# Moving the per-sample b2 row bias from GpSimd adds to accumulating GpSimd DMAs over pairs of row tiles, with new completion semaphores and an adjusted Pool schedule

A Trainium2 kernel in raw Bass, reviewed for correctness before it was run.

## The reference

~~~python
import numpy as np
import jax
import jax.numpy as jnp
def _softmax(x, axis=-1):
    return jax.nn.softmax(x, axis=axis)
def _gelu(x):
    return jax.nn.gelu(x, approximate=True)
def _silu(x):
    return jax.nn.silu(x)
def _sigmoid(x):
    return jax.nn.sigmoid(x)
def _layernorm(x, axis=-1, eps=1e-05):
    m = jnp.mean(x, axis=axis, keepdims=True)
    v = jnp.var(x, axis=axis, keepdims=True)
    return (x - m) / jnp.sqrt(v + eps)
def _scatter_add(tgt, idx, src, axis=0):
    return tgt.at[idx].add(src)
def _segment_sum(src, seg, n):
    return jax.ops.segment_sum(src, seg, n)
kernel_name = 'mk_cond_resid_d2_seqx_r2_54c91c'
def setup_inputs(seed: int=0):
    np.random.seed(seed)
    _w = jnp.asarray
    def _rec_inputs():
        import jax
        import jax.numpy as jnp
        _rk = jax.random.key(seed)
        x = -7.109e-05 + 0.9999 * jax.random.normal(jax.random.fold_in(_rk, 1), (8, 1024, 512), jnp.float32)
        _lenS = 1024 - jax.random.randint(jax.random.fold_in(_rk, 7), (8,), 0, max(1, 1024 // 4) + 1, jnp.int32)
        _lenS2 = 1024 - jax.random.randint(jax.random.fold_in(_rk, 8), (8,), 0, max(1, 1024 // 4) + 1, jnp.int32)
        itok_B_0_8 = jax.random.randint(jax.random.fold_in(_rk, 11), (8,), 0, 9, jnp.int32)
        itok_B_0_63 = jax.random.randint(jax.random.fold_in(_rk, 12), (8,), 0, 64, jnp.int32)
        return (x, itok_B_0_8, itok_B_0_63)
    x, itok_B_0_8, itok_B_0_63 = _rec_inputs()
    def _L0_cond_setup():
        import jax, jax.numpy as jnp
        import numpy as np
        LN_EPS = 1e-05
        key = jax.random.key(seed)
        ks = jax.random.split(key, 8)
        B, S, H, A, L = (32, 1024, 512, 128, 10)
        return {'hidden_states': jax.random.normal(ks[0], (B, S, H), dtype=jnp.float32), 'language_ids': jax.random.randint(ks[1], (B,), 0, L, dtype=jnp.int64), 'W1': jax.random.normal(ks[2], (L, H, A), dtype=jnp.float32) * (1.0 / np.sqrt(H)), 'b1': jnp.zeros((L, A), dtype=jnp.float32), 'W2': jax.random.normal(ks[3], (L, A, H), dtype=jnp.float32) * (1.0 / np.sqrt(A)), 'b2': jnp.zeros((L, H), dtype=jnp.float32), 'gamma': jnp.ones((L, H), dtype=jnp.float32), 'beta': jnp.zeros((L, H), dtype=jnp.float32)}
    _L0_cond_all = _L0_cond_setup()
    _L0_cond_in = {k: v for k, v in _L0_cond_all.items() if k in ('W1', 'b1', 'W2', 'b2', 'gamma', 'beta')}
    del _L0_cond_all
    def _L1_cond_setup():
        import jax, jax.numpy as jnp
        import numpy as np
        NUM_CATEGORIES = 64
        INPUT_DIM = 512
        HIDDEN_DIM = 512
        B = 128
        S = 64
        key = jax.random.key(seed)
        kx, kc, kw = jax.random.split(key, 3)
        x = jax.random.normal(kx, (B, S, INPUT_DIM), dtype=jnp.float32)
        cat_ids = jax.random.randint(kc, (B,), 0, NUM_CATEGORIES, dtype=jnp.int32)
        W = 0.02 * jax.random.normal(kw, (NUM_CATEGORIES, INPUT_DIM, HIDDEN_DIM), dtype=jnp.float32)
        b = jnp.zeros((NUM_CATEGORIES, HIDDEN_DIM), dtype=jnp.float32)
        return {'x': x, 'cat_ids': cat_ids, 'W': W, 'b': b}
    _L1_cond_all = _L1_cond_setup()
    _L1_cond_in = {k: v for k, v in _L1_cond_all.items() if k in ('W', 'b')}
    del _L1_cond_all
    return {'x': x, 'itok_B_0_8': itok_B_0_8, 'itok_B_0_63': itok_B_0_63, 'L0_cond_W1': _L0_cond_in['W1'], 'L0_cond_b1': _L0_cond_in['b1'], 'L0_cond_W2': _L0_cond_in['W2'], 'L0_cond_b2': _L0_cond_in['b2'], 'L0_cond_gamma': _L0_cond_in['gamma'], 'L0_cond_beta': _L0_cond_in['beta'], 'L1_cond_W': _L1_cond_in['W'], 'L1_cond_b': _L1_cond_in['b']}
def reference(x, itok_B_0_8, itok_B_0_63, L0_cond_W1, L0_cond_b1, L0_cond_W2, L0_cond_b2, L0_cond_gamma, L0_cond_beta, L1_cond_W, L1_cond_b):
    import jax
    import jax.numpy as jnp
    def _L0_cond_ref(hidden_states, language_ids, W1, b1, W2, b2, gamma, beta):
        import jax, jax.numpy as jnp
        import numpy as np
        LN_EPS = 1e-05
        w1 = W1[language_ids]
        w2 = W2[language_ids]
        h = jnp.einsum('bsh,bha->bsa', hidden_states, w1) + b1[language_ids][:, None, :]
        h = jax.nn.relu(h)
        adapted = jnp.einsum('bsa,bah->bsh', h, w2) + b2[language_ids][:, None, :]
        x = hidden_states + adapted
        mean = jnp.mean(x, axis=-1, keepdims=True)
        var = jnp.mean(jnp.square(x - mean), axis=-1, keepdims=True)
        normed = (x - mean) * jax.lax.rsqrt(var + LN_EPS)
        return normed * gamma[language_ids][:, None, :] + beta[language_ids][:, None, :]
    def _L1_cond_ref(x, cat_ids, W, b):
        import jax, jax.numpy as jnp
        import numpy as np
        NUM_CATEGORIES = 64
        INPUT_DIM = 512
        HIDDEN_DIM = 512
        B = 128
        S = 64
        selected_W = W[cat_ids]
        selected_b = b[cat_ids]
        out = jnp.einsum('bsd,bdh->bsh', x, selected_W) + selected_b[:, None, :]
        return out
    x = x + _L0_cond_ref(x, itok_B_0_8, L0_cond_W1, L0_cond_b1, L0_cond_W2, L0_cond_b2, L0_cond_gamma, L0_cond_beta)
    x = x + _L1_cond_ref(x, itok_B_0_63, L1_cond_W, L1_cond_b)
    return x
_drawn_inputs = setup_inputs
def setup_inputs(seed=0):
    import zlib
    import numpy as np
    out = dict(_drawn_inputs(seed))
    spreads = {'L0_cond_b1': (0.0, 0.1),
     'L0_cond_b2': (0.0, 0.1),
     'L0_cond_gamma': (1.0, 0.2),
     'L0_cond_beta': (0.0, 0.1),
     'L1_cond_b': (0.0, 0.1)}
    factors = {}
    for name, (base, spread) in spreads.items():
        noise = np.random.default_rng([zlib.crc32(name.encode()), seed]).standard_normal(out[name].shape)
        drawn = base * np.exp(spread * noise) if base else spread * noise
        out[name] = jnp.asarray(drawn.astype(out[name].dtype))
    for name, factor in factors.items():
        out[name] = (out[name] * factor).astype(out[name].dtype)
    return out
~~~

## The kernel before

This version passed the check below.

~~~python
from contextlib import ExitStack
import concourse.bass as bass
from concourse import mybir
P = 128
def cond_resid_kernel(nc, x_rows, x_cols, l0_ids, l1_ids, w1_all, w2_all, b2_all, b1_cols,
                      ln_cols, w_all, b_cols, out_cols):
    f32, f32r, i32 = mybir.dt.float32, mybir.dt.float32r, mybir.dt.int32
    ALU = mybir.AluOpType
    ACT = mybir.ActivationFunctionType
    ds = bass.ds
    SAMPLES = l0_ids.shape[1]
    D = x_rows.shape[1]
    A = w1_all.shape[1]
    KC = D // P
    BLOCK = KC
    NB = BLOCK * P
    TILES = x_rows.shape[0] // P
    PER = TILES // SAMPLES
    BLOCKS = TILES // BLOCK
    assert A == P and NB == 512 and D == 512 and PER == 2 * BLOCK
    EPS = 1e-05
    LOAD_COLS, LOAD_ROWS = 10, 6
    XHI, XLO, UP = 7, 6, 5
    BIAS_ROWS = 3
    DOWN = 0
    NORM = -1
    OUT = -7
    FINISH = -8
    LAST = TILES - 1 - FINISH
    PLAIN_UP, PLAIN_DOWN = 2 * PER, PER
    OPEN = 11
    WARM_UPS = 20
    def there(i):
        return 0 <= i < TILES
    def w_part(s):
        m, part = s // PER, s % PER - (3 if s // PER == 0 else 2)
        return m, part if 0 <= m < SAMPLES and -1 <= part < KC else None
    def turned(s):
        first = {1: s - 5, 2: s - 4}.get(s % BLOCK, -1)
        return (first, first + 1) if there(first) else ()
    with ExitStack() as ctx:
        def sb(name, shape, dt=f32):
            return ctx.enter_context(nc.sbuf_tensor(name, shape, dt))
        def ps(name):
            return ctx.enter_context(nc.psum_tensor(name, [P, 512], f32))
        def sem(name):
            return ctx.enter_context(nc.semaphore(name))
        XC, XR, WR, OS = 16, 8, 8, 4
        xT = sb("xT", [P, XC, NB])
        xrow = sb("xrow", [P, XR, D])
        xT_hi = sb("xT_hi", [P, KC, NB], f32r)
        xT_lo = sb("xT_lo", [P, KC, NB], f32r)
        hT = sb("hT", [P, 2, NB])
        hT_hi = sb("hT_hi", [P, 2, NB], f32r)
        hT_lo = sb("hT_lo", [P, 2, NB], f32r)
        y = sb("y", [P, WR, D])
        x1T_hi = sb("x1T_hi", [P, WR, NB], f32r)
        x1T_lo = sb("x1T_lo", [P, WR, NB], f32r)
        out_sb = sb("out_sb", [P, OS, NB])
        w1 = sb("w1", [P, 2, KC, A])
        w2 = sb("w2", [P, 2, D])
        w = sb("w", [P, KC, D])
        w1_hi = sb("w1_hi", [P, 2, KC, A], f32r)
        w1_lo = sb("w1_lo", [P, 2, KC, A], f32r)
        w2_hi = sb("w2_hi", [P, 2, D], f32r)
        w2_lo = sb("w2_lo", [P, 2, D], f32r)
        w_hi = sb("w_hi", [P, 2, KC, D], f32r)
        w_lo = sb("w_lo", [P, 2, KC, D], f32r)
        b2_rows = sb("b2_rows", [P, 2, D])
        b1 = sb("b1", [P, SAMPLES])
        gamma_beta = sb("gamma_beta", [P, SAMPLES, 2 * KC])
        b = sb("b", [P, SAMPLES, KC])
        ident = sb("ident", [P, P])
        ids0 = sb("ids0", [1, SAMPLES], i32)
        ids1 = sb("ids1", [1, SAMPLES], i32)
        eps = sb("eps", [P, 1])
        table = sb("table", [P, 1])
        stats = sb("stats", [P, WR, 6])
        mean_var = sb("mean_var", [P, WR, 2])
        std = sb("std", [P, WR])
        neg_half_var = sb("neg_half_var", [P, WR])
        rstd0 = sb("rstd0", [P, WR])
        newton = sb("newton", [P, WR])
        rstd = sb("rstd", [P, WR])
        shift = sb("shift", [P, WR])
        h_ps = [ps(f"h_ps{k}") for k in range(2)]
        down_ps = [ps(f"down_ps{k}") for k in range(2)]
        turn_ps = [ps(f"turn_ps{k}") for k in range(2)]
        out_ps = [ps(f"out_ps{k}") for k in range(2)]
        first_cols_in = [sem(f"first_cols_in{k}") for k in range(KC)]
        cols_in = [sem(f"cols_in{k}") for k in range(XC // 2)]
        rows_in = [sem(f"rows_in{k}") for k in range(XR // 2)]
        stored = [sem(f"stored{k}") for k in range(OS)]
        ids0_in, ids1_in = sem("ids0_in"), sem("ids1_in")
        w_in = sem("w_in")
        w1_in = [sem(f"w1_in{k}") for k in range(2)]
        w2_in = [sem(f"w2_in{k}") for k in range(2)]
        b2_in = [sem(f"b2_in{k}") for k in range(2)]
        b1_in = [sem(f"b1_in{m}") for m in range(SAMPLES)]
        gamma_beta_in = [sem(f"gamma_beta_in{m}") for m in range(SAMPLES)]
        b_in = [sem(f"b_in{m}") for m in range(SAMPLES)]
        up_done, down_done, turn_done, out_done = (sem(n) for n in ("up_done", "down_done", "turn_done", "out_done"))
        xhi_done, xlo_done = sem("xhi_done"), sem("xlo_done")
        relu_done, hhi_done, hlo_done = sem("relu_done"), sem("hhi_done"), sem("hlo_done")
        rowbias_done, y_done = sem("rowbias_done"), sem("y_done")
        stats_done, mean_var_done, std_done, rstd0_done, newton_done, rstd_done, shift_done, norm_done = (
            sem(n) for n in ("stats_done", "mean_var_done", "std_done", "rstd0_done", "newton_done", "rstd_done",
                             "shift_done", "norm_done"))
        merge_done, x1hi_done, x1lo_done, final_done = (
            sem(n) for n in ("merge_done", "x1hi_done", "x1lo_done", "final_done"))
        w1hi_done, w1lo_done, w2hi_done, w2lo_done, diag_done, whi_done, wlo_done = (
            sem(n) for n in ("w1hi_done", "w1lo_done", "w2hi_done", "w2lo_done", "diag_done", "whi_done", "wlo_done"))
        ident_zero, ident_done, eps_done = (sem(n) for n in ("ident_zero", "ident_done", "eps_done"))
        def wait_cols(engine, i):
            if i < KC:
                engine.wait_ge(first_cols_in[i], 16)
            else:
                pair, slots = i // 2, XC // 2
                before = 0 if pair % slots < KC // 2 else 1
                engine.wait_ge(cols_in[pair % slots], 16 * (pair // slots + before))
        block = ctx.enter_context(nc.Block())
        @block.sync
        def _(sp):
            row0 = {0: sp.value_load(l0_ids[0:1, 0:1], min_val=0, max_val=w1_all.shape[0] // D - 1)}
            row1 = {}
            def l0_row(m, rows):
                if m not in row0:
                    if m == 1:
                        sp.wait_ge(ids0_in, 16)
                    row0[m] = sp.value_load(ids0[0:1, m:m + 1], min_val=0, max_val=w1_all.shape[0] // D - 1)
                return sp.snap(row0[m] * rows)
            def l1_row(m, rows):
                if m not in row1:
                    if m == 0:
                        sp.wait_ge(ids1_in, 16)
                    row1[m] = sp.value_load(ids1[0:1, m:m + 1], min_val=0, max_val=w_all.shape[0] // D - 1)
                return sp.snap(row1[m] * rows)
            def load_w1(m):
                row = l0_row(m, D)
                if 2 <= m < 4:
                    sp.wait_ge(up_done, PER * (m - 1))
                if m >= 4:
                    sp.wait_ge(w1lo_done, m - 3)
                sp.dma_start(w1[:, m % 2], w1_all[ds(row, D), :].rearrange("(k p) a -> p k a", p=P)).then_inc(w1_in[m % 2], 16)
            def load_w2(m):
                row = l0_row(m, A)
                if m == 2:
                    sp.wait_ge(down_done, PER)
                if m >= 3:
                    sp.wait_ge(w2lo_done, m - 2)
                sp.dma_start(w2[:, m % 2], w2_all[ds(row, A), :]).then_inc(w2_in[m % 2], 16)
            def load_w(m):
                row = l1_row(m, D)
                if m >= 1:
                    sp.wait_ge(wlo_done, KC * m)
                sp.dma_start(w[:], w_all[ds(row, D), :].rearrange("(k p) n -> p k n", p=P)).then_inc(w_in, 16)
            def load_b1(m):
                row = l0_row(m, P)
                sp.dma_start(b1[:, m:m + 1], b1_cols[ds(row, P), :]).then_inc(b1_in[m], 16)
            def load_b2(m):
                row = l0_row(m, 1)
                if m >= 2:
                    sp.wait_ge(rowbias_done, PER * (m - 1))
                sp.dma_start(b2_rows[:, m % 2, :], b2_all[ds(row, 1), :].to_broadcast([P, D])
                             ).then_inc(b2_in[m % 2], 16)
            def load_gamma_beta(m):
                row = l0_row(m, P)
                sp.dma_start(gamma_beta[:, m, :], ln_cols[ds(row, P), :]).then_inc(gamma_beta_in[m], 16)
            def load_b(m):
                row = l1_row(m, P)
                sp.dma_start(b[:, m, :], b_cols[ds(row, P), :]).then_inc(b_in[m], 16)
            def load_first_cols(k):
                sp.dma_start(xT[:, k, :], x_cols[k * P:(k + 1) * P, 0:NB]).then_inc(first_cols_in[k], 16)
            def load_cols(i):
                m, half, k = i // PER, (i // BLOCK) % 2, i % KC
                if i >= XC:
                    sp.wait_ge(merge_done, i + 2 - XC)
                sp.dma_start(xT[:, i % XC:i % XC + 2, :],
                             x_cols[m * D + k * P:m * D + (k + 2) * P, half * NB:(half + 1) * NB]
                             .rearrange("(c p) n -> p c n", p=P)).then_inc(cols_in[i // 2 % (XC // 2)], 16)
            def load_rows(i):
                if i >= XR:
                    sp.wait_ge(y_done, i + 2 - XR)
                sp.dma_start(xrow[:, i % XR:i % XR + 2, :],
                             x_rows[i * P:(i + 2) * P, :].rearrange("(t p) d -> p t d", p=P)
                             ).then_inc(rows_in[i // 2 % (XR // 2)], 16)
            def store(i):
                m, half, k = i // PER, (i // BLOCK) % 2, i % KC
                sp.wait_ge(final_done, i + 1)
                sp.dma_start(out_cols[m * D + k * P:m * D + (k + 1) * P, half * NB:(half + 1) * NB],
                             out_sb[:, i % OS, :]).then_inc(stored[i % OS], 16)
            def opening():
                load_w1(0)
                load_first_cols(2)
                load_first_cols(3)
                load_w2(0)
                load_b1(0)
                load_rows(0)
                load_b2(0)
                load_cols(4)
                load_rows(2)
                load_cols(6)
                load_rows(4)
                load_w(0)
                load_gamma_beta(0)
                load_w1(1)
                load_cols(8)
                load_rows(6)
                load_cols(10)
                load_b1(1)
                load_w2(1)
                load_b2(1)
                load_cols(12)
                load_cols(14)
                load_rows(8)
                load_b(0)
                load_gamma_beta(1)
                load_w1(2)
            def step(s):
                if s % 2 == 0 and XC <= s + LOAD_COLS < TILES:
                    load_cols(s + LOAD_COLS)
                if (s + 12) % PER == 0 and 3 <= (s + 12) // PER < SAMPLES:
                    load_w1((s + 12) // PER)
                if (s + 9) % PER == 0 and 2 <= (s + 9) // PER < SAMPLES:
                    load_w2((s + 9) // PER)
                    load_b1((s + 9) // PER)
                if (s + 8) % PER == 0 and 2 <= (s + 8) // PER < SAMPLES:
                    load_b2((s + 8) // PER)
                if (s + 3) % PER == 0 and 2 <= (s + 3) // PER < SAMPLES:
                    load_gamma_beta((s + 3) // PER)
                if s % 2 == 0 and there(s + LOAD_ROWS):
                    load_rows(s + LOAD_ROWS)
                if (s + 1) % PER == 0 and 1 <= (s + 1) // PER < SAMPLES:
                    load_w((s + 1) // PER)
                if s % PER == 2 and PER <= s < TILES:
                    load_b(s // PER)
                if there(s + FINISH):
                    store(s + FINISH)
            opening()
            for s in range(4, LAST + 1):
                step(s)
            for k in range(OS):
                sp.wait_ge(stored[k], 16 * (TILES // OS))
        @block.scalar
        def _(act):
            def x_hi(i):
                wait_cols(act, i)
                if i >= PLAIN_UP + KC:
                    act.wait_ge(up_done, i - KC + 1)
                nc.scalar.copy(xT_hi[:, i % KC, :], xT[:, i % XC, :]).then_inc(xhi_done, 1)
            def w1_high(m):
                act.wait_ge(w1_in[m % 2], 16 * (m // 2 + 1))
                if m >= 4:
                    act.wait_ge(up_done, PER * (m - 1))
                nc.scalar.copy(w1_hi[:, m % 2], w1[:, m % 2]).then_inc(w1hi_done, 1)
            def w2_high(m):
                act.wait_ge(w2_in[m % 2], 16 * (m // 2 + 1))
                if m >= 3:
                    act.wait_ge(down_done, PER * (m - 1))
                nc.scalar.copy(w2_hi[:, m % 2], w2[:, m % 2]).then_inc(w2hi_done, 1)
            def w_high(m, k):
                act.wait_ge(diag_done, m + 1)
                if m >= 2:
                    act.wait_ge(out_done, PER * (m - 1))
                nc.scalar.copy(w_hi[:, m % 2, k], w[:, k]).then_inc(whi_done, 1)
            def relu(blk):
                m = blk // 2
                act.wait_ge(up_done, BLOCK * (blk + 1))
                if blk % 2 == 0:
                    act.wait_ge(b1_in[m], 16)
                if 2 <= blk < 4:
                    act.wait_ge(down_done, BLOCK * (blk - 1))
                if blk >= 4:
                    act.wait_ge(hlo_done, blk - 3)
                nc.scalar.activation(hT[:, blk % 2, :], h_ps[blk % 2][:], ACT.Relu, bias=b1[:, m:m + 1]
                                     ).then_inc(relu_done, 1)
            def h_high(blk):
                act.wait_ge(relu_done, blk + 1)
                if blk >= 4:
                    act.wait_ge(down_done, BLOCK * (blk - 1))
                nc.scalar.copy(hT_hi[:, blk % 2, :], hT[:, blk % 2, :]).then_inc(hhi_done, 1)
            def standard(i):
                r = i % WR
                act.wait_ge(mean_var_done, i + 1)
                nc.scalar.activation(std[:, r:r + 1], mean_var[:, r, 1:2], ACT.Sqrt, bias=eps[:]
                                     ).then_inc(std_done, 1)
            def normalise(i):
                r = slice(i % WR, i % WR + 1)
                act.wait_ge(shift_done, i + 1)
                nc.scalar.activation(y[:, i % WR, :], y[:, i % WR, :], ACT.Identity, bias=shift[:, r],
                                     scale=rstd[:, r]).then_inc(norm_done, 1)
            def x1_high(i):
                beta = KC + i % KC
                act.wait_ge(merge_done, i + 1)
                if i >= WR:
                    act.wait_ge(out_done, BLOCK * (i // BLOCK - 1))
                nc.scalar.activation(x1T_hi[:, i % WR, :], turn_ps[i % 2][:], ACT.Identity,
                                     bias=gamma_beta[:, i // PER, beta:beta + 1]).then_inc(x1hi_done, 1)
            def finish(i):
                act.wait_ge(out_done, i + 1)
                if i % PER == 0:
                    act.wait_ge(b_in[i // PER], 16)
                if i >= OS:
                    act.wait_ge(stored[i % OS], 16 * (i // OS))
                nc.scalar.activation(out_sb[:, i % OS, :], out_ps[i % 2][:], ACT.Identity,
                                     bias=b[:, i // PER, i % KC:i % KC + 1]).then_inc(final_done, 1)
            def opening():
                for k in range(2):
                    nc.scalar.dma_start(xT[:, k, :], x_cols[k * P:(k + 1) * P, 0:NB]).then_inc(first_cols_in[k], 16)
                nc.scalar.dma_start(ids0[:], l0_ids).then_inc(ids0_in, 16)
                nc.scalar.dma_start(ids1[:], l1_ids).then_inc(ids1_in, 16)
                act.wait_ge(eps_done, 1)
                nc.scalar.activation(table[:], eps[:], ACT.Sqrt)
                relu(0)
                standard(0)
                standard(1)
                normalise(0)
                standard(2)
                relu(1)
                normalise(1)
                standard(3)
                w_high(0, 0)
                normalise(2)
                normalise(3)
                w_high(0, 1)
                standard(4)
                w_high(0, 2)
                standard(5)
                w_high(0, 3)
                normalise(4)
                x1_high(0)
                x1_high(1)
                relu(2)
                h_high(2)
                x1_high(2)
                x1_high(3)
                normalise(5)
                standard(6)
                w2_high(1)
                standard(7)
                normalise(6)
                normalise(7)
                finish(0)
                standard(8)
                w1_high(2)
                x_hi(16)
                x1_high(4)
                x1_high(5)
                normalise(8)
                finish(1)
                x_hi(17)
                w_high(1, 0)
                standard(9)
                x1_high(6)
                x1_high(7)
                relu(3)
                h_high(3)
                finish(2)
                normalise(9)
                standard(10)
            def step(s):
                for i in turned(s):
                    x1_high(i)
                if there(s + FINISH):
                    finish(s + FINISH)
                if (s + UP) % BLOCK == BLOCK - 1 and there(s + UP):
                    relu((s + UP) // BLOCK)
                if there(s + XHI):
                    x_hi(s + XHI)
                if (s + UP) % BLOCK == BLOCK - 1 and there(s + UP):
                    h_high((s + UP) // BLOCK)
                if there(s + NORM):
                    normalise(s + NORM)
                m, part = s // PER, s % PER
                if part == 0 and m + 1 < SAMPLES:
                    w1_high(m + 1)
                if part == 4 and m + 1 < SAMPLES:
                    w2_high(m + 1)
                m, k = w_part(s)
                if k is not None and k >= 0:
                    w_high(m, k)
                if there(s + DOWN):
                    standard(s + DOWN)
            opening()
            for s in range(OPEN, LAST + 1):
                step(s)
        @block.vector
        def _(dve):
            nc.vector.memset(eps[:], EPS).then_inc(eps_done, 1)
            def add_rows(i):
                dve.wait_ge(down_done, i + 1)
                dve.wait_ge(rowbias_done, i + 1)
                if i >= WR:
                    dve.wait_ge(turn_done, BLOCK * (i // BLOCK - 1))
                nc.vector.tensor_tensor(y[:, i % WR, :], down_ps[i % 2][:], xrow[:, i % XR, :], ALU.add
                                        ).then_inc(y_done, 1)
            def statistics(i):
                dve.wait_ge(y_done, i + 1)
                nc.vector.bn_stats(stats[:, i % WR, :], y[:, i % WR, :]).then_inc(stats_done, 1)
            def mean_variance(i):
                dve.wait_ge(stats_done, i + 1)
                nc.vector.bn_aggr(mean_var[:, i % WR, :], stats[:, i % WR, :]).then_inc(mean_var_done, 1)
            def rstd_start(i):
                r = slice(i % WR, i % WR + 1)
                dve.wait_ge(std_done, i + 1)
                nc.vector.tensor_scalar(neg_half_var[:, r], mean_var[:, i % WR, 1:2], -0.5, -0.5 * EPS,
                                        ALU.mult, ALU.add)
                nc.vector.reciprocal(rstd0[:, r], std[:, r]).then_inc(rstd0_done, 1)
            def rstd_newton(i):
                r = slice(i % WR, i % WR + 1)
                dve.wait_ge(rstd0_done, i + 1)
                nc.vector.tensor_scalar(newton[:, r], neg_half_var[:, r], rstd0[:, r], rstd0[:, r],
                                        ALU.mult, ALU.mult).then_inc(newton_done, 1)
            def rstd_end(i):
                r = slice(i % WR, i % WR + 1)
                dve.wait_ge(newton_done, i + 1)
                nc.vector.tensor_scalar(rstd[:, r], newton[:, r], 1.5, rstd0[:, r], ALU.add, ALU.mult
                                        ).then_inc(rstd_done, 1)
            def mean_shift(i):
                r = slice(i % WR, i % WR + 1)
                dve.wait_ge(rstd_done, i + 1)
                nc.vector.tensor_scalar(shift[:, r], mean_var[:, i % WR, 0:1], rstd[:, r], -1.0,
                                        ALU.mult, ALU.mult).then_inc(shift_done, 1)
            def merge(i):
                gamma = i % KC
                dve.wait_ge(turn_done, i + 1)
                if i % PER == 0:
                    dve.wait_ge(gamma_beta_in[i // PER], 16)
                nc.vector.scalar_tensor_tensor(turn_ps[i % 2][:], turn_ps[i % 2][:],
                                               gamma_beta[:, i // PER, gamma:gamma + 1],
                                               xT[:, i % XC, :], ALU.mult, ALU.add).then_inc(merge_done, 1)
            def x1_low(i):
                beta = KC + i % KC
                dve.wait_ge(x1hi_done, i + 1)
                nc.vector.scalar_tensor_tensor(x1T_lo[:, i % WR, :], turn_ps[i % 2][:],
                                               gamma_beta[:, i // PER, beta:beta + 1],
                                               x1T_hi[:, i % WR, :].bitcast(f32),
                                               ALU.add, ALU.subtract).then_inc(x1lo_done, 1)
            def opening():
                add_rows(0)
                statistics(0)
                mean_variance(0)
                add_rows(1)
                for i in range(2, 5):
                    rstd_start(i - 2)
                    statistics(i - 1)
                    rstd_newton(i - 2)
                    mean_variance(i - 1)
                    rstd_end(i - 2)
                    add_rows(i)
                    mean_shift(i - 2)
                rstd_start(3)
                rstd_newton(3)
                statistics(4)
                rstd_end(3)
                mean_shift(3)
                mean_variance(4)
                add_rows(5)
                statistics(5)
                rstd_start(4)
                rstd_newton(4)
                mean_variance(5)
                rstd_end(4)
                add_rows(6)
                mean_shift(4)
                rstd_start(5)
                merge(0)
                rstd_newton(5)
                merge(1)
                rstd_end(5)
                x1_low(0)
                x1_low(1)
                mean_shift(5)
                add_rows(7)
                merge(2)
                merge(3)
                x1_low(2)
                x1_low(3)
                statistics(6)
                mean_variance(6)
                statistics(7)
                rstd_start(6)
                rstd_newton(6)
                mean_variance(7)
                rstd_end(6)
                rstd_start(7)
                rstd_newton(7)
                mean_shift(6)
                rstd_end(7)
                mean_shift(7)
                add_rows(8)
                statistics(8)
                mean_variance(8)
                merge(4)
                merge(5)
                rstd_start(8)
                rstd_newton(8)
                x1_low(4)
                rstd_end(8)
                x1_low(5)
                mean_shift(8)
                add_rows(9)
                statistics(9)
                merge(6)
                mean_variance(9)
                merge(7)
                x1_low(6)
                x1_low(7)
                rstd_start(9)
                rstd_newton(9)
                add_rows(10)
                rstd_end(9)
                statistics(10)
                mean_shift(9)
                mean_variance(10)
            def step(s):
                tiles = turned(s)
                if tiles:
                    for i in tiles:
                        merge(i)
                    if there(s + NORM):
                        rstd_start(s + NORM)
                        rstd_newton(s + NORM)
                    if there(s + DOWN):
                        add_rows(s + DOWN)
                    if there(s + NORM):
                        rstd_end(s + NORM)
                    for i in tiles:
                        x1_low(i)
                    if there(s + NORM):
                        mean_shift(s + NORM)
                    if there(s + DOWN):
                        statistics(s + DOWN)
                    if there(s + DOWN):
                        mean_variance(s + DOWN)
                    return
                if there(s + DOWN) and s % BLOCK != 0:
                    add_rows(s + DOWN)
                if there(s + NORM):
                    rstd_start(s + NORM)
                    rstd_newton(s + NORM)
                if there(s + NORM):
                    rstd_end(s + NORM)
                    mean_shift(s + NORM)
                if there(s + DOWN) and s % BLOCK == 0:
                    add_rows(s + DOWN)
                if there(s + DOWN):
                    statistics(s + DOWN)
                    mean_variance(s + DOWN)
            opening()
            for s in range(OPEN, LAST + 1):
                step(s)
        @block.gpsimd
        def _(pool):
            nc.gpsimd.memset(ident[:], 0.0).then_inc(ident_zero, 1)
            pool.wait_ge(ident_zero, 1)
            nc.gpsimd.affine_select(out=ident[:], in_=ident[:], compare_op=ALU.not_equal, fill=1.0, base=0,
                                    pattern=[[-1, P]], channel_multiplier=1).then_inc(ident_done, 1)
            def bias_rows(i):
                m = i // PER
                pool.wait_ge(rows_in[i // 2 % (XR // 2)], 16 * (i // XR + 1))
                if i % PER == 0:
                    pool.wait_ge(b2_in[m % 2], 16 * (m // 2 + 1))
                nc.gpsimd.tensor_tensor(xrow[:, i % XR, :], xrow[:, i % XR, :], b2_rows[:, m % 2, :],
                                        ALU.add).then_inc(rowbias_done, 1)
            def x_lo(i):
                pool.wait_ge(xhi_done, i - PLAIN_UP + 1)
                nc.gpsimd.tensor_tensor(xT_lo[:, i % KC, :], xT[:, i % XC, :],
                                        xT_hi[:, i % KC, :].bitcast(f32), ALU.subtract).then_inc(xlo_done, 1)
            def h_low(blk):
                pool.wait_ge(hhi_done, blk - 1)
                nc.gpsimd.tensor_tensor(hT_lo[:, blk % 2, :], hT[:, blk % 2, :],
                                        hT_hi[:, blk % 2, :].bitcast(f32), ALU.subtract).then_inc(hlo_done, 1)
            def w1_low(m):
                pool.wait_ge(w1hi_done, m - 1)
                nc.gpsimd.tensor_tensor(w1_lo[:, m % 2], w1[:, m % 2], w1_hi[:, m % 2].bitcast(f32),
                                        ALU.subtract).then_inc(w1lo_done, 1)
            def w2_low(m):
                pool.wait_ge(w2hi_done, m)
                nc.gpsimd.tensor_tensor(w2_lo[:, m % 2], w2[:, m % 2], w2_hi[:, m % 2].bitcast(f32),
                                        ALU.subtract).then_inc(w2lo_done, 1)
            def w_diagonal(m):
                pool.wait_ge(w_in, 16 * (m + 1))
                diagonal = w[:].rearrange("p k (j c) -> p (k j) c", c=P)[:, 0:KC * KC:KC + 1, :]
                nc.gpsimd.tensor_tensor(diagonal, diagonal, ident[:].unsqueeze(1).to_broadcast([P, KC, P]),
                                        ALU.add).then_inc(diag_done, 1)
            def w_low(m, k):
                pool.wait_ge(whi_done, KC * m + k + 1)
                nc.gpsimd.tensor_tensor(w_lo[:, m % 2, k], w[:, k], w_hi[:, m % 2, k].bitcast(f32),
                                        ALU.subtract).then_inc(wlo_done, 1)
            def opening():
                for i in range(6):
                    bias_rows(i)
                w_diagonal(0)
                w_low(0, 0)
                bias_rows(6)
                w_low(0, 1)
                bias_rows(7)
                w_low(0, 2)
                w_low(0, 3)
                h_low(2)
                w2_low(1)
                bias_rows(8)
                bias_rows(9)
                w1_low(2)
                x_lo(16)
                bias_rows(10)
                w_diagonal(1)
                w_low(1, 0)
                bias_rows(11)
                h_low(3)
                bias_rows(12)
                x_lo(17)
                bias_rows(13)
            def step(s):
                if OPEN + XLO < s + XLO < TILES:
                    x_lo(s + XLO)
                if there(s + BIAS_ROWS):
                    bias_rows(s + BIAS_ROWS)
                if (s + UP) % BLOCK == BLOCK - 1 and there(s + UP):
                    h_low((s + UP) // BLOCK)
                m, part = s // PER, s % PER
                if part == 0 and m + 1 < SAMPLES:
                    w1_low(m + 1)
                if part == 4 and m + 1 < SAMPLES:
                    w2_low(m + 1)
                m, k = w_part(s)
                if k == -1:
                    w_diagonal(m)
                elif k is not None:
                    w_low(m, k)
            pool.wait_ge(ident_done, 1)
            opening()
            for s in range(OPEN, TILES):
                step(s)
        @block.tensor
        def _(pe):
            def product(out, terms, first=True, last=True):
                for n, (lhsT, rhs) in enumerate(terms):
                    mm = nc.tensor.matmul(out, lhsT, rhs, start=first and n == 0,
                                          stop=last and n == len(terms) - 1)
                return mm
            def up(i):
                k, blk, m = i % KC, i // BLOCK, i // PER
                if i < PLAIN_UP:
                    wait_cols(pe, i)
                    if i % PER == 0:
                        pe.wait_ge(w1_in[m], 16)
                else:
                    pe.wait_ge(xlo_done, i - PLAIN_UP + 1)
                    if i % PER == 0:
                        pe.wait_ge(w1lo_done, m - 1)
                if k == 0 and blk >= 2:
                    pe.wait_ge(relu_done, blk - 1)
                if i < PLAIN_UP:
                    terms = [(w1[:, m, k], xT[:, i % XC, :])]
                else:
                    hi, lo = w1_hi[:, m % 2, k], w1_lo[:, m % 2, k]
                    terms = [(hi, xT_hi[:, k]), (lo, xT_hi[:, k]), (hi, xT_lo[:, k])]
                product(h_ps[blk % 2][:], terms, first=k == 0, last=k == KC - 1).then_inc(up_done, 1)
            def down(i):
                blk, m = i // BLOCK, i // PER
                rows = slice((i % BLOCK) * P, (i % BLOCK + 1) * P)
                if i < PLAIN_DOWN:
                    if i % BLOCK == 0:
                        pe.wait_ge(relu_done, blk + 1)
                    if i == 0:
                        pe.wait_ge(w2_in[0], 16)
                else:
                    if i % BLOCK == 0:
                        pe.wait_ge(hlo_done, blk - 1)
                    if i % PER == 0:
                        pe.wait_ge(w2lo_done, m)
                if i >= 2:
                    pe.wait_ge(y_done, i - 1)
                if i < PLAIN_DOWN:
                    terms = [(hT[:, blk % 2, rows], w2[:, 0, :])]
                else:
                    hi, lo = hT_hi[:, blk % 2, rows], hT_lo[:, blk % 2, rows]
                    terms = [(hi, w2_hi[:, m % 2]), (hi, w2_lo[:, m % 2]), (lo, w2_hi[:, m % 2])]
                product(down_ps[i % 2][:], terms).then_inc(down_done, 1)
            def turn(i):
                k, blk = i % KC, i // BLOCK
                if k == 0:
                    pe.wait_ge(norm_done, BLOCK * (blk + 1))
                if i >= 2 and i % 2 == 0:
                    pe.wait_ge(x1lo_done, i)
                for t in range(BLOCK):
                    mm = nc.tensor.transpose(turn_ps[i % 2][:, t * P:(t + 1) * P],
                                             y[:, (blk * BLOCK + t) % WR, k * P:(k + 1) * P], ident[:])
                mm.then_inc(turn_done, 1)
            def out(i):
                j, blk, m = i % KC, i // BLOCK, i // PER
                if i % PER == 0:
                    pe.wait_ge(wlo_done, KC * (m + 1))
                if j == 0:
                    pe.wait_ge(x1lo_done, BLOCK * (blk + 1))
                if i >= 2:
                    pe.wait_ge(final_done, i - 1)
                cols = slice(j * P, (j + 1) * P)
                terms = []
                for k in range(KC):
                    hi, lo = w_hi[:, m % 2, k, cols], w_lo[:, m % 2, k, cols]
                    x1 = (blk * BLOCK + k) % WR
                    terms += [(hi, x1T_hi[:, x1]), (lo, x1T_hi[:, x1]), (hi, x1T_lo[:, x1])]
                product(out_ps[i % 2][:], terms).then_inc(out_done, 1)
            def opening():
                for i in range(BLOCK):
                    up(i)
                down(0)
                down(1)
                up(4)
                up(5)
                down(2)
                down(3)
                up(6)
                up(7)
                down(4)
                down(5)
                up(8)
                down(6)
                up(9)
                turn(0)
                turn(1)
                up(10)
                up(11)
                down(7)
                turn(2)
                turn(3)
                up(12)
                out(0)
                up(13)
                down(8)
                out(1)
                turn(4)
                turn(5)
                up(14)
                down(9)
                out(2)
                turn(6)
                turn(7)
                up(15)
                out(3)
                down(10)
            def step(s):
                for i in turned(s):
                    turn(i)
                if there(s + DOWN):
                    down(s + DOWN)
                if there(s + UP):
                    up(s + UP)
                if there(s + OUT):
                    out(s + OUT)
            pe.wait_ge(ident_done, 1)
            for _ in range(WARM_UPS):
                nc.tensor.matmul(turn_ps[0][:, :P], ident[:], ident[:], start=True, stop=True)
            opening()
            for s in range(OPEN, TILES - OUT):
                step(s)
def kernel(x, itok_B_0_8, itok_B_0_63, L0_cond_W1, L0_cond_b1, L0_cond_W2, L0_cond_b2, L0_cond_gamma,
           L0_cond_beta, L1_cond_W, L1_cond_b):
    import numpy as np
    import concourse.bacc as bacc
    from concourse.bass_utils import run_bass_kernel_spmd
    x, W1, W2, W = (np.asarray(a) for a in (x, L0_cond_W1, L0_cond_W2, L1_cond_W))
    S, R, D = x.shape
    def columns(a):
        a = np.asarray(a)
        return a.reshape(a.shape[0], -1, P).transpose(0, 2, 1).reshape(a.shape[0] * P, -1)
    arrays = {
        "x_rows": x.reshape(S * R, D),
        "x_cols": x.transpose(0, 2, 1).reshape(S * D, R),
        "l0_ids": np.asarray(itok_B_0_8).reshape(1, S),
        "l1_ids": np.asarray(itok_B_0_63).reshape(1, S),
        "w1_all": W1.reshape(-1, W1.shape[-1]),
        "w2_all": W2.reshape(-1, D),
        "b2_all": np.asarray(L0_cond_b2),
        "b1_cols": columns(L0_cond_b1),
        "ln_cols": np.concatenate([columns(L0_cond_gamma), columns(L0_cond_beta)], axis=1),
        "w_all": W.reshape(-1, D),
        "b_cols": columns(L1_cond_b),
    }
    arrays = {n: np.ascontiguousarray(a) for n, a in arrays.items()}
    nc = bacc.Bacc("TRN2", target_bir_lowering=False, num_devices=1)
    args = [nc.dram_tensor(n, a.shape, mybir.dt.from_np(a.dtype), kind="ExternalInput").ap()
            for n, a in arrays.items()]
    out = nc.dram_tensor("out_cols", (S * D, R), mybir.dt.float32, kind="ExternalOutput").ap()
    cond_resid_kernel(nc, *args, out)
    r = run_bass_kernel_spmd(nc, [arrays], core_ids=[0])
    got = r.results[0]["out_cols"]
    return np.ascontiguousarray(got.reshape(S, D, R).transpose(0, 2, 1))
~~~

## The change

The change takes the addition of `b2` to the row tiles off the GpSimd compute path. The first eight tiles keep the `tensor_tensor` add. From tile 8 on, one accumulating DMA per pair of tiles adds the broadcast `b2_rows` slice into two `xrow` slots. Four `biased` semaphores, one per pair slot, tell the vector engine when a pair is ready, and `BIAS_ROWS` grows to 4 so that even steps issue whole pairs further ahead. `load_b2` now waits on `y_done`, because Pool no longer counts every row in `rowbias_done`.

~~~diff
--- before.py
+++ after.py
@@ -20,16 +20,17 @@
     assert A == P and NB == 512 and D == 512 and PER == 2 * BLOCK
     EPS = 1e-05
     LOAD_COLS, LOAD_ROWS = 10, 6
     XHI, XLO, UP = 7, 6, 5
-    BIAS_ROWS = 3
+    BIAS_ROWS = 4
     DOWN = 0
     NORM = -1
     OUT = -7
     FINISH = -8
     LAST = TILES - 1 - FINISH
     PLAIN_UP, PLAIN_DOWN = 2 * PER, PER
     OPEN = 11
+    POOL_BIAS = 8
     WARM_UPS = 20
     def there(i):
         return 0 <= i < TILES
     def w_part(s):
@@ -89,8 +90,9 @@
         out_ps = [ps(f"out_ps{k}") for k in range(2)]
         first_cols_in = [sem(f"first_cols_in{k}") for k in range(KC)]
         cols_in = [sem(f"cols_in{k}") for k in range(XC // 2)]
         rows_in = [sem(f"rows_in{k}") for k in range(XR // 2)]
+        biased = [sem(f"biased{k}") for k in range(XR // 2)]
         stored = [sem(f"stored{k}") for k in range(OS)]
         ids0_in, ids1_in = sem("ids0_in"), sem("ids1_in")
         w_in = sem("w_in")
         w1_in = [sem(f"w1_in{k}") for k in range(2)]
@@ -159,9 +161,9 @@
                 sp.dma_start(b1[:, m:m + 1], b1_cols[ds(row, P), :]).then_inc(b1_in[m], 16)
             def load_b2(m):
                 row = l0_row(m, 1)
                 if m >= 2:
-                    sp.wait_ge(rowbias_done, PER * (m - 1))
+                    sp.wait_ge(y_done, PER * (m - 1))
                 sp.dma_start(b2_rows[:, m % 2, :], b2_all[ds(row, 1), :].to_broadcast([P, D])
                              ).then_inc(b2_in[m % 2], 16)
             def load_gamma_beta(m):
                 row = l0_row(m, P)
@@ -388,9 +390,13 @@
         def _(dve):
             nc.vector.memset(eps[:], EPS).then_inc(eps_done, 1)
             def add_rows(i):
                 dve.wait_ge(down_done, i + 1)
-                dve.wait_ge(rowbias_done, i + 1)
+                if i < POOL_BIAS:
+                    dve.wait_ge(rowbias_done, i + 1)
+                else:
+                    pair, slots = i // 2, XR // 2
+                    dve.wait_ge(biased[pair % slots], 16 * (pair // slots))
                 if i >= WR:
                     dve.wait_ge(turn_done, BLOCK * (i // BLOCK - 1))
                 nc.vector.tensor_tensor(y[:, i % WR, :], down_ps[i % 2][:], xrow[:, i % XR, :], ALU.add
                                         ).then_inc(y_done, 1)
@@ -562,8 +568,16 @@
                 if i % PER == 0:
                     pool.wait_ge(b2_in[m % 2], 16 * (m // 2 + 1))
                 nc.gpsimd.tensor_tensor(xrow[:, i % XR, :], xrow[:, i % XR, :], b2_rows[:, m % 2, :],
                                         ALU.add).then_inc(rowbias_done, 1)
+            def bias_pair(i):
+                m = i // PER
+                pool.wait_ge(rows_in[i // 2 % (XR // 2)], 16 * (i // XR + 1))
+                if i % PER == 0:
+                    pool.wait_ge(b2_in[m % 2], 16 * (m // 2 + 1))
+                nc.gpsimd.dma_start(xrow[:, i % XR:i % XR + 2, :],
+                                    b2_rows[:, m % 2, :].unsqueeze(1).to_broadcast([P, 2, D]),
+                                    accum_op=ALU.add).then_inc(biased[i // 2 % (XR // 2)], 16)
             def x_lo(i):
                 pool.wait_ge(xhi_done, i - PLAIN_UP + 1)
                 nc.gpsimd.tensor_tensor(xT_lo[:, i % KC, :], xT[:, i % XC, :],
                                         xT_hi[:, i % KC, :].bitcast(f32), ALU.subtract).then_inc(xlo_done, 1)
@@ -599,25 +613,22 @@
                 w_low(0, 2)
                 w_low(0, 3)
                 h_low(2)
                 w2_low(1)
-                bias_rows(8)
-                bias_rows(9)
+                bias_pair(8)
                 w1_low(2)
                 x_lo(16)
-                bias_rows(10)
+                bias_pair(10)
                 w_diagonal(1)
                 w_low(1, 0)
-                bias_rows(11)
                 h_low(3)
-                bias_rows(12)
+                bias_pair(12)
                 x_lo(17)
-                bias_rows(13)
             def step(s):
                 if OPEN + XLO < s + XLO < TILES:
                     x_lo(s + XLO)
-                if there(s + BIAS_ROWS):
-                    bias_rows(s + BIAS_ROWS)
+                if there(s + BIAS_ROWS) and (s + BIAS_ROWS) % 2 == 0:
+                    bias_pair(s + BIAS_ROWS)
                 if (s + UP) % BLOCK == BLOCK - 1 and there(s + UP):
                     h_low((s + UP) // BLOCK)
                 m, part = s // PER, s % PER
                 if part == 0 and m + 1 < SAMPLES:
~~~

## The check

The check is the build for the chip, then a run in the instruction-level simulator with its race detector on. The run must end, and the outputs must be finite and agree with the reference within bounds. The ways it can end:

A. it passes
B. a data race: two accesses to the same memory (SBUF, PSUM or DRAM) that nothing orders, a PSUM bank conflict among them
C. a semaphore race: a wait that different increments can meet, or an increment or clear that is not ordered with a wait and can change what the wait sees
D. deadlock or hang: instructions wait on each other for ever, whether the build finds the cycle, the simulator stops, or the run times out
E. NaN or inf turns up in an output or on the way
F. wrong values: finite, but they differ from the reference by more than the check allows
G. a read of memory that was never written or still holds another tile's data, or an access out of bounds
H. the build refuses the kernel: no space, an operand or instruction that the hardware rules do not allow, or a check of the builder such as low-precision accumulation
I. the chip stops the program with an error

## The review, before the run

Constants: TILES = 64, PER = 8, BLOCK = 4, XR = 8, so `xrow` has four pair slots. OPEN = 11 and POOL_BIAS = 8.

**Coverage of pairs (least trusted).** `add_rows(i)` needs a DMA for every even i from 8 to 62.
- The opening issues `bias_pair(8)`, `bias_pair(10)` and `bias_pair(12)`, which cover rows 8 to 13.
- The loop is `for s in range(OPEN, TILES)` with the guard `(s + BIAS_ROWS) % 2 == 0`.
- At s = 11 the index is 15, which is odd and skipped. At s = 12 it is 16.
- Pair 14 would need s = 10, which the loop never visits, and the opening does not contain it.
- In the old version BIAS_ROWS was 3, so s = 11 gave row 14 and the opening ended at 13. That hand-over was exact; the new one leaves a hole.

**What the hole does.** Pair 14 has index 7 and slot 3.
- `add_rows(14)` runs `dve.wait_ge(biased[pair % slots], 16 * (pair // slots))`, which is `biased[3] >= 16`.
- Pair 3 (rows 6, 7) went through `bias_rows`, so it adds nothing to `biased[3]`. The first increment that exists comes from `bias_pair(22)`.
- `bias_pair(22)` waits for `rows_in[3] >= 48`, that is, loads 6, 14 and 22.
- `load_rows(22)` waits for `y_done >= 22 + 2 - 8 = 16`, which needs `add_rows(14)` and `add_rows(15)`.
- `y_done` stops at 14. DVE waits on Pool's DMA, Pool waits on SP's load, and SP waits on DVE.

A late increment cannot rescue the wait and let wrong values through, because the cycle closes first. DVE stops in step 14 after `merge(10)`, `merge(11)` and the start of rstd for tile 13. The other engines then drain into their own waits.

**Can something fail earlier?**
- *xrow, load against accumulate:* `bias_pair(8)` waits for `rows_in[0] >= 32`, the second load of the slot. The same formula holds for 10 and 12. Safe.
- *xrow, accumulate against DVE read:* DVE waits for the full 16 on the pair's own semaphore. Safe.
- *xrow, reuse:* `load_rows` waits on `y_done`, and DVE raises that only after seeing `biased`. Safe.
- *Shared `biased` semaphore:* the next DMA on a slot needs a load that waits on `y_done`, so two DMAs of one slot are never in flight together. Counts of 16, 32 and up are unambiguous.
- *b2_rows:* `load_b2(m)` waits for `y_done >= PER*(m-1)`. Every bias read of sample m-2 finished before those row adds, through `rowbias_done` or `biased`. Ordered transitively. Pool's `b2_in` wait at i = 8 and 16 still stands, since those are multiples of PER.
- *rowbias_done:* eight increments; only `add_rows(0..7)` wait on it, up to 8. Consistent.
- *DMA form:* fp32 to fp32, issued from GpSimd. The Trainium skill's page on DMA bandwidth and descriptors ties accumulation to the software descriptor path and allows a repeated source. The destination `xrow[:, i % XR:i % XR + 2, :]` names each element once, and both sides are [128, 2, 512]. Even i keeps the two slots inside the ring.
- *Space:* large SBUF tensors total about 200 KiB per partition and the small ones add about 1 KiB, under the roughly 208 KiB given by the skill's SBUF page. About 90 semaphores are used out of the 256 on the core, of which some are reserved.
- *PSUM:* no bank use changed.
- *Numerics:* an fp32 add in either form; a missing bias would only show as wrong values if the run got past tile 14.

The only remaining alternative is a builder refusal of the accumulating SBUF-to-SBUF DMA with a zero-step source, for which no rule was found.

Chances: A 1%, B 2%, C 1%, D 92%, E 0%, F 1%, G 0%, H 2%, I 1%.

Forecast: D

## The result

The version deadlocked.

~~~text
DeadlockException: Deadlock detected!
simulate(): machine quiescent with 8 timeline(s) still parked — deadlock:
  core 0 I-2063: parked on SemWait { wait: SyncWait { sync_type: semaphore, id: 119, ant_name: Some("biased3"), wait_mode: sem_ge_imm, wait_value: Some(16), wait_reg: None }, receive_overhead_ns: 11 }
  core 0 I-304: parked on SemWait { wait: SyncWait { sync_type: semaphore, id: 179, ant_name: Some("final_done"), wait_mode: sem_ge_imm, wait_value: Some(8), wait_reg: None }, receive_overhead_ns: 0 }
  core 0 I-3215: parked on SemWait { wait: SyncWait { sync_type: semaphore, id: 161, ant_name: Some("xhi_done"), wait_mode: sem_ge_imm, wait_value: Some(7), wait_reg: None }, receive_overhead_ns: 35 }
  core 0 I-3217: parked on DeviceAcquire { device: Engine { engine: Pool, component: WAIT_STAGE }, role: OTHER, parts: DeviceParts { mask: 65535, mode: 0 } }
  core 0 I-3746: parked on SemWait { wait: SyncWait { sync_type: semaphore, id: 178, ant_name: Some("x1lo_done"), wait_mode: sem_ge_imm, wait_value: Some(12), wait_reg: None }, receive_overhead_ns: 12 }
  core 0 I-953: parked on SemWait { wait: SyncWait { sync_type: semaphore, id: 174, ant_name: Some("shift_done"), wait_mode: sem_ge_imm, wait_value: Some(14), wait_reg: None }, receive_overhead_ns: 8 }
  core 0 I-955: parked on DeviceAcquire { device: Engine { engine: Activation, component: WAIT_STAGE }, role: OTHER, parts: DeviceParts { mask: 65535, mode: 0 } }
  core 0 I-957: parked on DeviceAcquire { device: Engine { engine: Activation, component: WAIT_STAGE }, role: OTHER, parts: DeviceParts { mask: 65535, mode: 0 } }
  Core 0: PL waits for ACT, ACT waits for DVE, DVE waits for PL.
  Core 0: PL is stuck at I-3215 (TensorTensor, kernel.py:582): xhi_done (Sem161) is 6 and must be >= 7. ACT I-961 (TensorCopy, kernel.py:252) would add 1, but comes 5 instructions after I-953, where ACT is stuck; 41 more instructions would add to it.
  Core 0: ACT is stuck at I-953 (Activation, kernel.py:292): shift_done (Sem174) is 13 and must be >= 14. DVE I-2072 (TensorScalarPtr, kernel.py:428) would add 1, but comes 5 instructions after I-2063, where DVE is stuck; 50 more instructions would add to it.
  Core 0: DVE is stuck at I-2063 (EventSemaphore, just before kernel.py:401): biased3 (Sem119) is 0 and must be >= 16. PL I-3227 (DMACopy, kernel.py:577) would add 16, but comes 6 instructions after I-3215, where PL is stuck; 5 more instructions would add to it.
[cut]
~~~

## The repair

A later version passed the same check. Against the failing version:

~~~diff
--- before.py
+++ after.py
@@ -623,6 +623,7 @@
                 h_low(3)
                 bias_pair(12)
                 x_lo(17)
+                bias_pair(14)
             def step(s):
                 if OPEN + XLO < s + XLO < TILES:
                     x_lo(s + XLO)
~~~

## Why

**The fault.** One pair of row tiles is never biased. The opening issues `bias_pair(8)`, `bias_pair(10)` and `bias_pair(12)`, which cover rows 8 to 13. The Pool loop is `for s in range(OPEN, TILES)` with `OPEN = 11`. Its guard is `if there(s + BIAS_ROWS) and (s + BIAS_ROWS) % 2 == 0:` with `BIAS_ROWS = 4`.

At s = 11 the index is 15, which is odd and skipped. At s = 12 it is 16. Index 14 would need s = 10, which the loop never visits. The old code joined exactly: its opening ended at row 13, and s = 11 with an offset of 3 gave row 14.

**How the message comes about.** Tile 14 is in pair 7, so `add_rows(14)` waits for `biased[3]` to reach 16 * (7 // 4) = 16. Rows 6 and 7 went through `bias_rows`, which does not touch `biased`. The first increment of `biased[3]` in the code is `bias_pair(22)`. After it only 30, 38, 46, 54 and 62 follow, which matches the tool's "5 more instructions would add to it."

The three engines then stand as follows in code order:

- **DVE, step 14.** `turned(14)` is (10, 11). The branch runs both merges, then `rstd_start(13)` and `rstd_newton(13)`, then parks in `add_rows(14)`. `mean_shift(13)` stands later in the same branch, so `shift_done` stays at 13.
- **ACT, step 14.** `x_hi(21)` comes before `normalise(13)`, so `xhi_done` reaches 6 (tiles 16 to 21). `normalise(13)` needs `shift_done` >= 14 and parks. `x_hi(22)` belongs to step 15.
- **Pool, step 16.** `x_lo(22)` needs `xhi_done` >= 22 - 16 + 1 = 7 and parks. `bias_pair(22)` belongs to step 18.

So DVE waits for Pool's `bias_pair(22)`, which stands behind `x_lo(22)`. That waits for ACT's `x_hi(22)`, which stands behind `normalise(13)`. That waits for DVE's `mean_shift(13)`, which stands behind `add_rows(14)`. This is the cycle the tool prints.

Two other parked engines follow from it. SP waits in `store(7)` for `final_done` >= 8, and `finish(7)` is in ACT's step 15. PE waits in `out(8)` for `x1lo_done` >= 12, but DVE had only finished `x1_low` up to tile 9.

The missing increment could not have been made up later. `add_rows(62)` needs 16 * (31 // 4) = 112 on `biased[3]`, and six DMAs supply 96.

**The repair.** The single added line `bias_pair(14)` ends the opening. It waits for `rows_in[3]` >= 32, and the load of rows 14 and 15 has as its own wait eight row adds (`y_done` >= 8). Its completion brings `biased[3]` to 16, which frees `add_rows(14)` and `add_rows(15)`. It also puts every later count on that semaphore back in step: pair 22 gives 32, up to pair 62 at 112.

It is a cure and does not merely silence the check. Lowering the wait would have let DVE read rows 14 and 15 without `b2`; the added DMA performs the missing addition as well as the missing increment. The repair changes nothing else, so the accumulating DMA, the `y_done` wait in `load_b2` and the offset of 4 all stand in the version that passed.

## On a chip

The fault would hang a chip too: engines whose semaphore waits cannot be met stay parked, and the execute would end in a timeout (not run). This rests on the order of the waits in the code and on the Trainium skill's page on debugging hangs, which names an unsatisfiable set of semaphore waits as a cause.

## The review in hindsight

The review was right in cause and letter. The deciding step was listing which even indices the opening and the loop issue: "Pair 14 would need s = 10, which the loop never visits, and the opening does not contain it." It then matched that to `biased[3] >= 16` and named `bias_pair(22)` as the first increment. It also placed DVE correctly, after the merges of 10 and 11 and the start of rstd for tile 13.

The one flaw is the path of the cycle: "DVE waits on Pool's DMA, Pool waits on SP's load, and SP waits on DVE." Those dependences are real, since `load_rows(22)` needs `y_done` >= 16, but neither end was reached. Pool parks in step 16 at `x_lo(22)`, before `bias_pair(22)` in step 18. SP parks in step 15 at `store(7)`, before `load_rows(22)` in step 16. Walking Pool's steps from 14 to 18, and then ACT's steps 14 and 15, would have shown that the cycle closes through ACT's `normalise(13)`.

## What to carry to other kernels

When a hand-written opening hands over to a steady loop, and the look-ahead offset or the stride changes, list every index that each side issues and check that the union has no gap. A larger look-ahead moves the loop's first index up: here `OPEN + BIAS_ROWS` went from 14 to 15, past the pair 14 that the opening had left to the loop. For a semaphore with a fixed amount per trip, compare the total supplied with the last wait: here six DMAs gave 96 against a need of 112. To name the cycle the simulator will print, walk each in-order engine to its first unmet wait, because an earlier wait may close the loop sooner.
